# A change to a kernel

A Trainium2 kernel in Tile for eight cores. Each change is traced through the code before it is run; then its result is given, and at the end why.

## The inputs

From the reference program:

~~~python
kernel_name = 'mk_adaln_d1_jaxref_r8_604416'
~~~

The reference program's inputs, by name, type and shape, before any split over the cores:

~~~text
L0_attn_x: bfloat16 [32, 256, 128]
L0_attn_w_qkv: bfloat16 [384, 128]
L0_attn_b_qkv: bfloat16 [384]
L0_attn_w1_write: bfloat16 [64, 128]
L0_attn_w2_write: bfloat16 [64, 128]
L0_attn_w1_read: bfloat16 [64, 128]
L0_attn_w2_read: bfloat16 [64, 128]
L0_attn_w_out: bfloat16 [128, 128]
L0_attn_b_out: bfloat16 [128]
L0_attn_decay_logits: bfloat16 [16]
L0_attn_bias_scale: bfloat16 [16]
L0_ffn_Wg: bfloat16 [128, 8]
L0_ffn_W1: bfloat16 [8, 128, 256]
L0_ffn_W2: bfloat16 [8, 128, 256]
L0_ffn_W3: bfloat16 [8, 256, 128]
L0_c: bfloat16 [32, 128]
L0_wmod: bfloat16 [128, 768]
~~~

## The kernel

This version passes the check below.

~~~python
from concourse import mybir
import concourse.bass as bass
A = mybir.AluOpType
AF = mybir.ActivationFunctionType
AX = mybir.AxisListType
F = mybir.dt.float32
BF = mybir.dt.bfloat16
HF = mybir.dt.float16
SH = ("core_a", "core_b", "hbm")
def input_shard_spec():
    return {"L0_attn_x": (SH, None, None), "L0_c": (SH, None)}
def bcast(ap, axis, n):
    ap = ap.unsqueeze(axis)
    shape = list(ap.shape)
    shape[axis] = n
    return ap.to_broadcast(shape)
def kernel(tc, ins, outs):
    nc = tc.nc
    V, S, G, T = nc.vector, nc.scalar, nc.gpsimd, nc.tensor
    NB = 4
    x_d = ins["L0_attn_x"]
    out_v = outs[0].rearrange("(r b) (p n) d -> b p r (n d)", r=8, n=2)
    from contextlib import ExitStack
    with ExitStack() as es:
        cp = es.enter_context(tc.sbuf_pool(name="const", bufs=1))
        wk = es.enter_context(tc.sbuf_pool(name="work", bufs=2))
        big = es.enter_context(tc.sbuf_pool(name="big", bufs=3))
        dr = es.enter_context(tc.tile_pool(name="dram", bufs=1, space=bass.MemoryType.DRAM))
        x = cp.tile([128, NB, 2, 128], BF, name="x")
        def load_x(eng, b0, b1):
            eng.dma_start(out=x[:, b0:b1].rearrange("p b n d -> p b (n d)"), in_=x_d[b0:b1].rearrange("b (p n) d -> p b (n d)", n=2))
        c_sb = cp.tile([4, 128], BF, name="c_sb")
        wmod = cp.tile([128, 768], BF, name="wmod")
        wT = cp.tile([128, 6, 128], BF, name="wT")
        load_x(nc.sync, 0, 1)
        S.dma_start(out=c_sb[:], in_=ins["L0_c"][:, :])
        S.dma_start(out=wmod[:], in_=ins["L0_wmod"][:, :])
        nc.sync.dma_start_transpose(wT[:, 0:3, :].rearrange("p s o -> p (s o)").unsqueeze(1), ins["L0_attn_w_qkv"][:, :])
        for i, nm in enumerate(["w1_read", "w2_read", "w1_write", "w2_write"]):
            nc.sync.dma_start_transpose(wT[:, 3 + i // 2, 64 * (i % 2):64 * (i % 2) + 64].unsqueeze(1), ins["L0_attn_" + nm][:, :])
        S.preload_act_table_set("natural_log_exp_and_others")
        load_x(nc.sync, 1, 4)
        dl = cp.tile([128, 2, 16], BF, name="dl")
        nc.sync.dma_start(out=dl[:, 0, :], in_=ins["L0_attn_decay_logits"][:].partition_broadcast(128))
        nc.sync.dma_start(out=dl[:, 1, :], in_=ins["L0_attn_bias_scale"][:].partition_broadcast(128))
        bq = cp.tile([128, 384], BF, name="bq")
        G.memset(bq[:], 0.0)
        nc.sync.dma_start(out=bq[0:1, :], in_=ins["L0_attn_b_qkv"][:].unsqueeze(0))
        nc.sync.dma_start_transpose(wT[:, 5:6, :], ins["L0_attn_w_out"][:, :])
        bout = cp.tile([1, 128], BF, name="bout")
        nc.sync.dma_start(out=bout[:], in_=ins["L0_attn_b_out"][:].unsqueeze(0))
        wg = cp.tile([128, 8], BF, name="wg")
        nc.sync.dma_start(out=wg[:], in_=ins["L0_ffn_Wg"][:, :])
        w1 = cp.tile([128, 8, 256], BF, name="w1")
        w2 = cp.tile([128, 8, 256], BF, name="w2")
        w3 = cp.tile([128, 8, 2, 128], BF, name="w3")
        nc.sync.dma_start(out=w1[:], in_=ins["L0_ffn_W1"].rearrange("e d h -> d e h"))
        nc.sync.dma_start(out=w2[:], in_=ins["L0_ffn_W2"].rearrange("e d h -> d e h"))
        nc.sync.dma_start(out=w3[:].rearrange("p e k d -> p (e k) d"), in_=ins["L0_ffn_W3"].rearrange("e (k p) d -> p (e k) d", p=128))
        ident = cp.tile([128, 128], BF, name="ident")
        G.memset(ident[:], 1.0)
        G.affine_select(ident[:], ident[:], pattern=[[1, 128]], compare_op=A.is_equal, fill=0.0, base=0, channel_multiplier=-1)
        identh = cp.tile([128, 128], HF, name="identh")
        epst = cp.tile([128, 1], F, name="epst")
        V.memset(epst[:], 1e-5)
        row0 = cp.tile([128, 128], HF, name="row0")
        V.memset(row0[:], 0.0)
        V.memset(row0[0:1, :], 1.0)
        pos = cp.tile([128, 2], F, name="pos")
        G.iota(pos[:], pattern=[[128, 2]], base=-128, channel_multiplier=1, allow_small_or_imprecise_dtypes=True)
        qtok = [cp.tile([128, 2, 2112], BF, name=f"qtok{i}") for i in range(2)]
        ktok = [cp.tile([128, 2, 8, 128], BF, name=f"ktok{i}") for i in range(2)]
        K2 = [cp.tile([128, 8, 128], BF, name=f"K2_{i}") for i in range(2)]
        vtok = [cp.tile([128, 2, 16, 9], HF, name=f"vtok{b}") for b in range(NB)]
        hT = [cp.tile([128, 257], HF, name=f"hT{b}") for b in range(NB)]
        msk = cp.tile([128, 2, 64], BF, name="msk")
        G.memset(msk[:], 0.0)
        G.memset(msk[:, 1, 0:31], 1.0)
        G.affine_select(msk[:, 0, 0:31], msk[:, 0, 0:31], pattern=[[-4, 31]], compare_op=A.is_ge, fill=-1e36, base=-4, channel_multiplier=1)
        G.affine_select(msk[:, 1, 0:31], msk[:, 1, 0:31], pattern=[[-4, 31]], compare_op=A.is_ge, fill=0.0, base=-4, channel_multiplier=1)
        for j in range(4):
            G.affine_select(msk[:, 0, 31:63], msk[:, 0, 31:63], pattern=[[-4, 32]], compare_op=A.not_equal, fill=2.0 ** (-34 * (j - 2)), base=-j, channel_multiplier=1)
            G.affine_select(msk[:, 1, 31:63], msk[:, 1, 31:63], pattern=[[-4, 32]], compare_op=A.not_equal, fill=-2.0 ** (17 + 34 * (j - 2)), base=-j, channel_multiplier=1)
        def fill_tok(i):
            E = V if i == 0 else G
            E.memset(qtok[i][:].rearrange("p k x -> p (k x)").bitcast(F), 0.0)
            E.memset(ktok[i][:].rearrange("p k i x -> p (k i x)").bitcast(F), 0.0)
            for kb in range(2):
                V.tensor_copy(qtok[i][:, kb, 0:2048].rearrange("p (h x) -> p h x", x=128)[:, :, 64:128], bcast(msk[:, 0], 1, 16))
                V.tensor_copy(ktok[i][:, kb, :, 64:128], bcast(msk[:, 1], 1, 8))
        fill_tok(0)
        for i in range(2):
            V.memset(K2[i][64:128].rearrange("p i x -> p (i x)").bitcast(F), 0.0)
        for b in range(NB):
            G.memset(vtok[b][:, :, :, 8:9], 1.0)
            V.memset(hT[b][:, 0:1], 0.0)
        fill_tok(1)
        sel4 = cp.tile([4, 4, 128], F, name="sel4")
        G.memset(sel4[:], 1.0)
        G.affine_select(sel4[:], sel4[:], pattern=[[1, 4], [0, 128]], compare_op=A.is_equal, fill=0.0, base=0, channel_multiplier=-1)
        tieb = cp.tile([128, 8], F, name="tieb")
        G.iota(tieb[:], pattern=[[1, 8]], base=0, channel_multiplier=0, allow_small_or_imprecise_dtypes=True)
        gbo = cp.tile([128, NB, 128], HF, name="gbo")
        G.memset(gbo[:], 0.0)
        x1 = [cp.tile([128, 2, 128], F, name=f"x1_{b}") for b in range(NB)]
        h2T = [cp.tile([128, 256], HF, name=f"h2T{b}") for b in range(NB)]
        hw = [cp.tile([128, 8, 256], BF, name=f"hw{b}") for b in range(NB)]
        ys = [cp.tile([128, 256], BF, name=f"ys{b}") for b in range(NB)]
        ev = [cp.tile([128, 8, 256], BF, name=f"ev{b}") for b in range(NB)]
        gab = cp.tile([128, NB, 2, 128], F, name="gab")
        wo = cp.tile([128, NB, 128], HF, name="wo")
        mod = cp.tile([128, 6, 4], F, name="mod")
        wqkvT = cp.tile([128, 384], BF, name="wqkvT")
        wl = cp.tile([128, 2, 2, 6, 16], BF, name="wl")
        fac = cp.tile([128, 2, 2, 16], F, name="fac")
        wmf = cp.tile([128, 768], F, name="wmf")
        scT = cp.tile([128, 4], F, name="scT")
        with tc.psum_pool(name="psA", bufs=1) as ps:
            def mt(shape, dt, name, tag="p"):
                return ps.tile(shape, dt, name=name, tag=tag, bufs={"p": 2, "z": 1}[tag])
            def stats(src, mv, n):
                st = wk.tile([128, n, 6], F, name="st", bufs=3)
                for i in range(n):
                    V.bn_stats(st[:, i, :], src[:, i, :])
                    V.bn_aggr(mv[:, i, :], st[:, i, :])
            def rstd(mv, rs, nm):
                S.activation(rs, mv[:, :, 1], AF.Ln, bias=epst[:])
                S.activation(rs, rs, AF.Exp, scale=-0.5)
                V.scalar_tensor_tensor(nm, mv[:, :, 0], -1.0, rs, op0=A.mult, op1=A.mult)
            xn = [cp.tile([128, 2, 128], HF, name=f"xn{b}") for b in range(NB)]
            mv1 = cp.tile([128, NB, 2, 2], F, name="mv1")
            rs1 = cp.tile([128, NB, 2], F, name="rs1")
            nm1 = cp.tile([128, NB, 2], F, name="nm1")
            def norm1(b0, b1):
                for b in range(b0, b1):
                    stats(x[:, b], mv1[:, b], 2)
                rstd(mv1[:, b0:b1].rearrange("p b n s -> p (b n) s"), rs1[:, b0:b1].rearrange("p b n -> p (b n)"), nm1[:, b0:b1].rearrange("p b n -> p (b n)"))
                for b in range(b0, b1):
                    for n in range(2):
                        (V if b == 0 else G).tensor_scalar(xn[b][:, n, :], x[:, b, n, :], rs1[:, b, n:n + 1], nm1[:, b, n:n + 1], op0=A.mult, op1=A.add)
            norm1(0, 1)
            ctp = mt([128, 4], BF, "ctp")
            T.transpose(ctp[:], c_sb[:], ident[0:4, 0:4])
            ce = cp.tile([128, 4], F, name="ce")
            S.activation(ce[:], ctp[:], AF.Exp, scale=-1.0)
            V.tensor_scalar_add(ce[:], ce[:], 1.0)
            V.reciprocal(ce[:], ce[:])
            V.tensor_tensor(scT[:], ctp[:], ce[:], op=A.mult)
            S.copy(wmf[:, 0:256], wmod[:, 0:256])
            mp = mt([128, 6, 4], F, "mp", "z")
            for j in (0, 1):
                T.matmul(mp[:, j, :], lhsT=wmf[:, j * 128:(j + 1) * 128], rhs=scT[:], start=True, stop=True)
            V.tensor_copy(mod[:, 0, :], mp[:, 0, :])
            V.tensor_scalar_add(mod[:, 1, :], mp[:, 1, :], 1.0)
            V.tensor_scalar_mul(wqkvT[:, 0:128], wT[:, 0, :], 8 ** -0.5)
            V.tensor_copy(wqkvT[:, 128:384], wT[:, 1:3, :].rearrange("p a b -> p (a b)"))
            for rw in range(2):
                src = wT[:, 3 + rw, :].rearrange("p (w h c) -> p w c h", w=2, c=4)
                for w in range(2):
                    V.tensor_copy(wl[:, rw, w, 0:4, :], src[:, w])
                    V.tensor_copy(wl[:, rw, w, 4:6, :], src[:, w, 1:3, :])
            V.tensor_scalar_mul(bq[0:1, 0:128], bq[0:1, 0:128], 8 ** -0.5)
            lnd = cp.tile([128, 16], F, name="lnd")
            S.activation(lnd[:], dl[:, 0, :], AF.Exp, scale=-1.0)
            S.activation(lnd[:], lnd[:], AF.Ln, bias=1.0)
            arg = cp.tile([128, 2, 2, 16], F, name="arg")
            for kb in range(2):
                V.tensor_scalar(arg[:, kb, 0, :], lnd[:], pos[:, kb:kb + 1], -1.0, op0=A.mult, op1=A.mult)
                V.tensor_scalar(arg[:, kb, 1, :], lnd[:], pos[:, kb:kb + 1], None, op0=A.mult)
            S.activation(fac[:], arg[:], AF.Exp)
            V.tensor_tensor(fac[:, :, 0, :], fac[:, :, 0, :], bcast(dl[:, 1, :], 1, 2), op=A.mult)
            def late_setup():
                V.tensor_copy(identh[:], ident[:])
                V.tensor_scalar_mul(tieb[:], tieb[:], -1e-6)
                S.copy(wmf[:, 256:768], wmod[:, 256:768])
                yield
                for j in (3, 4):
                    T.matmul(mp[:, j, :], lhsT=wmf[:, j * 128:(j + 1) * 128], rhs=scT[:], start=True, stop=True)
                V.tensor_copy(mod[:, 3, :], mp[:, 3, :])
                V.tensor_scalar_add(mod[:, 4, :], mp[:, 4, :], 1.0)
                yield
                gp = mt([4, 2, 128], F, "gp", "z")
                for i, j in enumerate((2, 5)):
                    T.matmul(gp[:, i, :], lhsT=scT[:], rhs=wmf[:, j * 128:(j + 1) * 128], start=True, stop=True)
                gm = cp.tile([4, 2, 128], F, name="gm")
                gs = cp.tile([4, 2, 128], F, name="gs")
                gv = cp.tile([4, 2, 128], F, name="gv")
                V.tensor_scalar(gs[:], gp[:], 0.0, 2.0, op0=A.is_ge, op1=A.mult)
                V.tensor_copy(gv[:], gp[:])
                V.scalar_tensor_tensor(gm[:], gv[:], -1.0, gv[:], op0=A.mult, op1=A.max)
                V.tensor_scalar_max(gm[:], gm[:], 0.25)
                V.scalar_tensor_tensor(gm[:], gs[:], -1.0, gm[:], op0=A.add, op1=A.mult)
                yield
                for h in range(2):
                    gbp = mt([128, 2, 2, 128], F, "gbp", "z")
                    for b in range(2):
                        T.matmul(gbp[:, b].rearrange("p a d -> p (a d)"), lhsT=sel4[:, 2 * h + b, :], rhs=gm[:].rearrange("p a d -> p (a d)"), start=True, stop=True)
                    S.copy(gab[:, 2 * h:2 * h + 2], gbp[:])
                    yield
                G.tensor_tensor(gbo[0:1], gab[0:1, :, 0, :], bcast(bout[:], 1, NB), op=A.mult)
                G.tensor_tensor(wo[:], gab[:, :, 0, :], bcast(wT[:, 5, :], 1, NB), op=A.mult)
                yield
            res = {}
            def q_(v, o):
                return v[..., o:o + 8]
            def phase_p(b):
                E = V if b == 0 else G
                xp = mt([128, 256], F, "xp")
                xpv = xp[:].rearrange("p (q n) -> p n q", n=2)
                for n in range(2):
                    T.matmul(xpv[:, n, :], lhsT=xn[b][:, n, :], rhs=ident[:], start=True, stop=True)
                V.tensor_scalar(hT[b][:, 1:257], xp[:], mod[:, 1, b:b + 1], mod[:, 0, b:b + 1], op0=A.mult, op1=A.add)
                yield
                q, k, v = qtok[b % 2], ktok[b % 2], vtok[b]
                P = wk.tile([128, 2, 6, 2, 2, 16], BF, name="P")
                qkv = wk.tile([128, 2, 384], F, name="qkv")
                for kb in range(2):
                    cur = hT[b][:, 1 + 128 * kb:129 + 128 * kb]
                    prv = hT[b][:, 128 * kb:128 + 128 * kb]
                    pb = mt([128, 2, 6, 2, 16], F, "pb")
                    pbv = pb[:].rearrange("p w c r h -> p (w c) r h")
                    T.matmul(pbv[:, :, 0, :], lhsT=cur, rhs=wl[:, 0].rearrange("p w c h -> p (w c h)"), start=True, stop=True)
                    T.matmul(pbv[:, 6:12, 1, :], lhsT=cur, rhs=wl[:, 1, 1].rearrange("p c h -> p (c h)"), start=True, stop=True)
                    T.matmul(pbv[:, 0:6, 1, :], lhsT=prv, rhs=wl[:, 1, 0].rearrange("p c h -> p (c h)"), start=True, stop=True)
                    S.copy(P[:].rearrange("p w c k r h -> p (w c) k (r h)")[:, :, kb, :], pbv.rearrange("p w r h -> p w (r h)"))
                    pa = mt([128, 384], F, "pa")
                    T.matmul(pa[:], lhsT=cur, rhs=wqkvT[:], start=True, stop=False)
                    T.matmul(pa[:], lhsT=row0[:], rhs=bq[:], start=False, stop=True)
                    V.tensor_copy(qkv[:, kb, :], pa[:]) if kb == 0 else S.copy(qkv[:, kb, :], pa[:])
                    yield
                qf = qkv[:, :, 0:128].rearrange("p k (h e) -> p k h e", e=8)
                kf = qkv[:, :, 128:256].rearrange("p k (h e) -> p k h e", e=8)
                p1 = P[:, 0].rearrange("p c k r h -> p c (k r h)")
                p2 = P[:, 1].rearrange("p c k r h -> p c (k r h)")
                L = wk.tile([128, 6, 64], BF, name="L")
                Y = wk.tile([128, 6, 64], BF, name="Y")
                V.tensor_tensor(L[:, 0:3], bcast(p1[:, 0], 1, 3), p2[:, 1:4], op=A.mult)
                V.tensor_tensor(L[:, 3:6], p1[:, 2:5], p2[:, 3:6], op=A.mult)
                G.tensor_tensor(Y[:, 0:3], p1[:, 1:4], bcast(p2[:, 0], 1, 3), op=A.mult)
                E.tensor_tensor(Y[:, 3:6], p1[:, 3:6], p2[:, 2:5], op=A.mult)
                V.tensor_tensor(L[:], L[:], Y[:], op=A.subtract)
                E.tensor_tensor(Y[:], L[:], L[:], op=A.mult)
                qv = q[:].rearrange("p k (w y) -> p k w y", w=2)[:, :, :, 0:1024].rearrange("p k w (i x) -> p k w i x", x=128)
                kv = k[:, :, :, 0:64].rearrange("p k i (w x) -> p k w i x", w=2)
                q5 = qkv[:, :, 0:128].rearrange("p k (w i e) -> p k w i e", w=2, e=8)
                k5 = qkv[:, :, 128:256].rearrange("p k (w i e) -> p k w i e", w=2, e=8)
                for kb in range(2):
                    for r in range(2):
                        G.tensor_copy(q_(qv[:, kb], 8 * r), q5[:, kb])
                        G.tensor_copy(q_(kv[:, kb], 16 * r), k5[:, kb])
                    E.tensor_tensor(q_(qv[:, kb], 16), q5[:, kb], q_(qv[:, kb], 0), op=A.subtract)
                    E.tensor_tensor(q_(kv[:, kb], 8), k5[:, kb], q_(kv[:, kb], 0), op=A.subtract)
                ss = wk.tile([128, 64], F, name="ss")
                V.tensor_reduce(ss[:], Y[:].rearrange("p c m -> p m c"), axis=AX.X, op=A.add)
                V.tensor_scalar_max(ss[:], ss[:], 1e-24)
                S.activation(ss[:], ss[:], AF.Ln)
                S.activation(ss[:], ss[:], AF.Exp, scale=-0.5)
                g = wk.tile([128, 2, 2, 16], F, name="g")
                V.tensor_tensor(g[:].rearrange("p k r h -> p (k r h)"), ss[:], fac[:].rearrange("p k r h -> p (k r h)"), op=A.mult)
                Lv = L[:].rearrange("p c (k r w i) -> p k r w i c", k=2, r=2, w=2)
                gv_ = g[:].rearrange("p k r (w i) -> p k r w i", w=2)
                for kb in range(2):
                    V.tensor_tensor(qv[:, kb, :, :, 24:30], Lv[:, kb, 0], bcast(gv_[:, kb, 0], 3, 6), op=A.mult)
                    V.tensor_tensor(kv[:, kb, :, :, 24:27], Lv[:, kb, 1, :, :, 3:6], bcast(gv_[:, kb, 1], 3, 3), op=A.mult)
                    V.tensor_tensor(kv[:, kb, :, :, 27:30], Lv[:, kb, 1, :, :, 0:3], bcast(gv_[:, kb, 1], 3, 3), op=A.mult)
                qk = wk.tile([128, 2, 16, 8], F, name="qk")
                V.tensor_tensor(qk[:], qf, kf, op=A.mult)
                V.tensor_copy(v[:, :, :, 0:8], qkv[:, :, 256:384].rearrange("p k (h e) -> p k h e", e=8))
                pd = wk.tile([128, 32], F, name="pd")
                V.tensor_reduce(pd[:], qk[:].rearrange("p k h e -> p (k h) e"), axis=AX.X, op=A.add)
                S.activation(pd[:], pd[:], AF.Exp)
                vd = wk.tile([128, 32, 9], BF, name="vd")
                G.tensor_tensor(vd[:], v[:].rearrange("p k h e -> p (k h) e"), bcast(pd[:], 2, 9), op=A.mult)
                Q = wk.tile([128, 2, 16, 128], BF, name="Q")
                K = wk.tile([128, 2, 8, 128], BF, name="K")
                res[b] = (Q, K, vd)
                nc.sync.dma_start_transpose(K[:, 0], k[:, 0].rearrange("p i x -> p (i x)"))
                nc.sync.dma_start_transpose(Q[:, 0, 0:8], q[:, 0, 0:1024])
                nc.sync.dma_start_transpose(Q[:, 0, 8:16], q[:, 0, 1024:2048])
                nc.scalar.dma_start(out=K2[b % 2][0:64], in_=K[0:64, 0])
                nc.sync.dma_start_transpose(Q[:, 1], q[:, 1, 0:2048])
                nc.sync.dma_start_transpose(K[:, 1], k[:, 1].rearrange("p i x -> p (i x)"))
                yield
            def phase_a(b):
                Q, K, vd = res[b]
                op = ps.tile([128, 2, 16, 9], F, name="op", tag="op", bufs=1)
                res[b] = op
                v = vtok[b]
                pend = []
                def pv(pt, ty, h0):
                    kb, qb = ((0, 0), (0, 1), (1, 1))[ty]
                    for m in range(8):
                        h = h0 + m
                        T.matmul(op[:, qb, h, :], lhsT=pt[:, m, :], rhs=v[:, kb, h, :], start=False, stop=ty == 2 and h == 15, skip_group_check=True)
                for ty in range(3):
                    kb, qb = ((0, 0), (0, 1), (1, 1))[ty]
                    ks = K2[b % 2] if ty == 1 else K[:, kb]
                    for h0 in (0, 8):
                        u = ps.tile([128, 8, 128], F, name="su", tag="su", bufs=2)
                        for m in range(8):
                            T.matmul(u[:, m, :], lhsT=ks[:, m, :], rhs=Q[:, qb, h0 + m, :], start=m % 4 == 0, stop=m % 4 == 3, skip_group_check=True)
                        pt = big.tile([128, 8, 128], BF, name="pt", bufs=4)
                        S.activation(pt[:].rearrange("p m q -> p (m q)"), u[:].rearrange("p m q -> p (m q)"), AF.Exp)
                        pend.append((pt, ty, h0))
                        if ty == 0 and h0 == 0:
                            T.matmul(op[:].rearrange("p k h e -> p (k h e)"), lhsT=ident[:], rhs=vd[:].rearrange("p m e -> p (m e)"), start=True, stop=False, skip_group_check=True)
                        while len(pend) > 1:
                            pv(*pend.pop(0))
                        yield
                pv(*pend.pop(0))
            def phase_z(b):
                op = res[b]
                om = op[:].rearrange("p k h e -> p (k h) e")
                rc = wk.tile([128, 32], F, name="rc")
                V.reciprocal(rc[:], om[:, :, 8])
                o = wk.tile([128, 2, 128], HF, name="o")
                V.tensor_tensor(o[:].rearrange("p k (h e) -> p (k h) e", e=8), om[:, :, 0:8], bcast(rc[:], 2, 8), op=A.mult)
                yield
                to = mt([128, 2, 128], HF, "to", "z")
                for kb in range(2):
                    T.transpose(to[:, kb, :], o[:, kb, :], identh[:])
                oT = wk.tile([128, 256], HF, name="oT")
                V.tensor_copy(oT[:], to[:].rearrange("p k t -> p (k t)"))
                yield
                wp = mt([128, 2, 128], F, "wp", "z")
                for n in range(2):
                    T.matmul(wp[:, n, :], lhsT=row0[:], rhs=gbo[:, b, :], start=True, stop=False)
                    T.matmul(wp[:, n, :], lhsT=oT[:].rearrange("p (q n) -> p n q", n=2)[:, n, :], rhs=wo[:, b, :], start=False, stop=True)
                V.tensor_tensor(x1[b][:], wp[:], x[:, b], op=A.add)
                mv = wk.tile([128, 2, 2], F, name="mv")
                rs = wk.tile([128, 2], F, name="rs")
                nm = wk.tile([128, 2], F, name="nm")
                stats(x1[b], mv, 2)
                rstd(mv, rs[:], nm[:])
                xn2 = wk.tile([128, 2, 128], HF, name="xn2")
                for n in range(2):
                    (V if b == NB - 1 else G).tensor_scalar(xn2[:, n, :], x1[b][:, n, :], rs[:, n:n + 1], nm[:, n:n + 1], op0=A.mult, op1=A.add)
                yield
                th = mt([128, 2, 128], HF, "th", "z")
                for n in range(2):
                    T.transpose(th[:, n, :], xn2[:, n, :], identh[:])
                V.tensor_scalar(h2T[b][:], th[:].rearrange("p n t -> p (n t)"), mod[:, 4, b:b + 1], mod[:, 3, b:b + 1], op0=A.mult, op1=A.add)
                yield
                lp = mt([128, 2, 8], F, "lp", "z")
                for n in range(2):
                    T.matmul(lp[:, n, :], lhsT=h2T[b][:, 128 * n:128 * n + 128], rhs=wg[:], start=True, stop=True)
                lg = wk.tile([128, 2, 8], F, name="lg")
                V.tensor_tensor(lg[:], lp[:], bcast(tieb[:], 1, 2), op=A.add)
                mx = wk.tile([128, 2, 8], F, name="mx")
                for n in range(2):
                    V.max(mx[:, n, :], lg[:, n, :])
                keep = wk.tile([128, 2, 8], F, name="keep")
                ex = wk.tile([128, 2, 8], F, name="ex")
                V.tensor_tensor(keep[:], lg[:], mx[:, :, 1:2].to_broadcast([128, 2, 8]), op=A.is_ge)
                V.tensor_tensor(ex[:], lg[:], mx[:, :, 0:1].to_broadcast([128, 2, 8]), op=A.subtract)
                S.activation(ex[:], ex[:], AF.Exp)
                V.tensor_tensor(ex[:], ex[:], keep[:], op=A.mult)
                sm = wk.tile([128, 2], F, name="sm")
                V.tensor_reduce(sm[:], ex[:], axis=AX.X, op=A.add)
                V.reciprocal(sm[:], sm[:])
                cw = wk.tile([128, 2, 8], BF, name="cw")
                V.tensor_tensor(cw[:], ex[:], bcast(sm[:], 2, 8), op=A.mult)
                yield
                tcw = mt([8, 2, 128], BF, "tcw", "z")
                for n in range(2):
                    T.transpose(tcw[:, n, :], cw[:, n, :], ident[:])
                cwT = wk.tile([8, 256], BF, name="cwT")
                V.tensor_copy(cwT[:], tcw[:].rearrange("p n t -> p (n t)"))
                cd = dr.tile([8, 256], BF, name=f"cd{b}")
                nc.sync.dma_start(out=cd[:], in_=cwT[:])
                wb = big.tile([128, 8, 256], BF, name="wb", bufs=2)
                nc.sync.dma_start(out=wb[:].rearrange("p e t -> p (e t)"), in_=cd[:].rearrange("e t -> (e t)").partition_broadcast(128))
                E = G if b < NB - 1 else V
                E.tensor_tensor(hw[b][:, 0:4], wb[:, 0:4], bcast(h2T[b][:], 1, 4), op=A.mult)
                V.tensor_tensor(hw[b][:, 4:8], wb[:, 4:8], bcast(h2T[b][:], 1, 4), op=A.mult)
                yield
            from itertools import chain
            def drive(main, bg, per):
                for _ in main:
                    for _ in range(per):
                        if next(bg, 0) is None:
                            continue
                for _ in bg:
                    pass
            norm1(1, 4)
            drive(phase_p(0), phase_p(1), 1)
            drive(phase_a(0), chain(late_setup(), phase_p(2)), 2)
            drive(phase_a(1), chain(phase_z(0), phase_p(3)), 2)
            drive(phase_a(2), phase_z(1), 1)
            drive(phase_a(3), phase_z(2), 1)
            for _ in phase_z(3):
                pass
        with tc.psum_pool(name="psM", bufs=1, reuse_waits="tile") as ps, \
                tc.collective(replica_groups=[list(range(8))], shared_outs=[e[:] for e in ev], sems=NB) as cc:
            for b in range(NB):
                yp = ps.tile([128, 2, 128], F, name="yp", tag="yp", bufs=2)
                for e in range(8):
                    u = ps.tile([128, 2, 256], F, name="u", tag="u", bufs=3)
                    v = ps.tile([128, 2, 256], F, name="v", tag="v", bufs=3)
                    for m in range(2):
                        T.matmul(u[:, m, :], lhsT=w1[:, e, 128 * m:128 * m + 128], rhs=h2T[b][:], start=True, stop=True)
                    for m in range(2):
                        T.matmul(v[:, m, :], lhsT=w2[:, e, 128 * m:128 * m + 128], rhs=hw[b][:, e, :], start=True, stop=True)
                    su = wk.tile([128, 2, 256], BF, name="silu", bufs=3)
                    S.activation(su[:], u[:], AF.Silu)
                    hh = wk.tile([128, 2, 256], BF, name="hh", bufs=3)
                    V.tensor_tensor(hh[:], su[:], v[:], op=A.mult)
                    for n in range(2):
                        for m in range(2):
                            T.matmul(yp[:, n, :], lhsT=hh[:, m, 128 * n:128 * n + 128], rhs=w3[:, e, m, :], start=(e == 0 and n == 0 and m == 0), stop=(e == 7 and m == 1), skip_group_check=True)
                yt = wk.tile([128, 2, 128], F, name="yt")
                V.tensor_tensor(yt[:], yp[:], bcast(gab[:, b, 1, :], 1, 2), op=A.mult)
                V.tensor_tensor(ys[b][:].rearrange("p (n d) -> p n d", n=2), yt[:], x1[b][:], op=A.add)
                cc.remote_dma_broadcast_einops(ev[b][:], ys[b][:], remote_sem=cc.sems[b], repeat="R p f -> S p R f")
            for b in range(NB):
                cc.wait_inc(cc.sems[b], 16, acquire=[ev[b][:]])
                nc.sync.dma_start(out=out_v[b], in_=ev[b][:])
~~~

## The check

Each version is built for the chip and then run in the instruction-level simulator with its race detector on. The run must end, and the outputs must be finite and agree with the reference within bounds. A version can fail by a data race, a semaphore race, a deadlock, NaN or inf, wrong values, a read of memory that it has not written, or a refusal by the build. The simulator fills memory that was never written with NaN and refuses most reads of bytes that still belong to an earlier tile. Tile gives a tile its slot at its first write; tiles of one tag take their slots in the order in which the code first writes them, while other ready work may be reordered; a deadlock over slots is found when the kernel is built. The race detector takes semaphore waits and drains, with what follows from them, as order. Queue order serves between TensorE's matmuls and transposes, except in the row-tile case below; on another engine it does not order a compute instruction's write after an earlier compute instruction's read, whatever the distance. It also counts as data races, when nothing orders them, two engines on one PSUM bank and 32-partition quadrant, reads included; two matmuls from different row tiles of one tiling mode into one bank and quadrant; and two Pool instructions in which different Q7 cores both read or both write the same 16 partitions, the cores being counted from each operand's start partition. A wait on an engine's compute instruction covers its earlier compute instructions. Most reads of SBUF or PSUM bytes last written under another tensor's name are refused, padding included.

## Change 1, to the kernel above

~~~diff
--- before.py
+++ after.py
@@ -31,77 +31,33 @@
             eng.dma_start(out=x[:, b0:b1].rearrange("p b n d -> p b (n d)"), in_=x_d[b0:b1].rearrange("b (p n) d -> p b (n d)", n=2))
         c_sb = cp.tile([4, 128], BF, name="c_sb")
         wmod = cp.tile([128, 768], BF, name="wmod")
-        wT = cp.tile([128, 6, 128], BF, name="wT")
+        wraw = cp.tile([128, 5, 128], BF, name="wraw")
         load_x(nc.sync, 0, 1)
         S.dma_start(out=c_sb[:], in_=ins["L0_c"][:, :])
+        nc.sync.dma_start(out=wraw[:, 0:3, :], in_=ins["L0_attn_w_qkv"].rearrange("(s p) d -> p s d", p=128))
         S.dma_start(out=wmod[:], in_=ins["L0_wmod"][:, :])
-        nc.sync.dma_start_transpose(wT[:, 0:3, :].rearrange("p s o -> p (s o)").unsqueeze(1), ins["L0_attn_w_qkv"][:, :])
         for i, nm in enumerate(["w1_read", "w2_read", "w1_write", "w2_write"]):
-            nc.sync.dma_start_transpose(wT[:, 3 + i // 2, 64 * (i % 2):64 * (i % 2) + 64].unsqueeze(1), ins["L0_attn_" + nm][:, :])
+            (nc.sync if i % 2 else S).dma_start(out=wraw[64 * (i % 2):64 * (i % 2) + 64, 3 + i // 2, :], in_=ins["L0_attn_" + nm][:, :])
         S.preload_act_table_set("natural_log_exp_and_others")
         load_x(nc.sync, 1, 4)
+        bq = cp.tile([128, 384], BF, name="bq")
+        V.memset(bq[:], 0.0)
+        nc.sync.dma_start(out=bq[0:1, :], in_=ins["L0_attn_b_qkv"][:].unsqueeze(0))
         dl = cp.tile([128, 2, 16], BF, name="dl")
         nc.sync.dma_start(out=dl[:, 0, :], in_=ins["L0_attn_decay_logits"][:].partition_broadcast(128))
         nc.sync.dma_start(out=dl[:, 1, :], in_=ins["L0_attn_bias_scale"][:].partition_broadcast(128))
-        bq = cp.tile([128, 384], BF, name="bq")
-        G.memset(bq[:], 0.0)
-        nc.sync.dma_start(out=bq[0:1, :], in_=ins["L0_attn_b_qkv"][:].unsqueeze(0))
-        nc.sync.dma_start_transpose(wT[:, 5:6, :], ins["L0_attn_w_out"][:, :])
-        bout = cp.tile([1, 128], BF, name="bout")
-        nc.sync.dma_start(out=bout[:], in_=ins["L0_attn_b_out"][:].unsqueeze(0))
-        wg = cp.tile([128, 8], BF, name="wg")
-        nc.sync.dma_start(out=wg[:], in_=ins["L0_ffn_Wg"][:, :])
-        w1 = cp.tile([128, 8, 256], BF, name="w1")
-        w2 = cp.tile([128, 8, 256], BF, name="w2")
-        w3 = cp.tile([128, 8, 2, 128], BF, name="w3")
-        nc.sync.dma_start(out=w1[:], in_=ins["L0_ffn_W1"].rearrange("e d h -> d e h"))
-        nc.sync.dma_start(out=w2[:], in_=ins["L0_ffn_W2"].rearrange("e d h -> d e h"))
-        nc.sync.dma_start(out=w3[:].rearrange("p e k d -> p (e k) d"), in_=ins["L0_ffn_W3"].rearrange("e (k p) d -> p (e k) d", p=128))
         ident = cp.tile([128, 128], BF, name="ident")
         G.memset(ident[:], 1.0)
         G.affine_select(ident[:], ident[:], pattern=[[1, 128]], compare_op=A.is_equal, fill=0.0, base=0, channel_multiplier=-1)
-        identh = cp.tile([128, 128], HF, name="identh")
         epst = cp.tile([128, 1], F, name="epst")
         V.memset(epst[:], 1e-5)
         row0 = cp.tile([128, 128], HF, name="row0")
         V.memset(row0[:], 0.0)
         V.memset(row0[0:1, :], 1.0)
-        pos = cp.tile([128, 2], F, name="pos")
-        G.iota(pos[:], pattern=[[128, 2]], base=-128, channel_multiplier=1, allow_small_or_imprecise_dtypes=True)
-        qtok = [cp.tile([128, 2, 2112], BF, name=f"qtok{i}") for i in range(2)]
-        ktok = [cp.tile([128, 2, 8, 128], BF, name=f"ktok{i}") for i in range(2)]
-        K2 = [cp.tile([128, 8, 128], BF, name=f"K2_{i}") for i in range(2)]
-        vtok = [cp.tile([128, 2, 16, 9], HF, name=f"vtok{b}") for b in range(NB)]
         hT = [cp.tile([128, 257], HF, name=f"hT{b}") for b in range(NB)]
-        msk = cp.tile([128, 2, 64], BF, name="msk")
-        G.memset(msk[:], 0.0)
-        G.memset(msk[:, 1, 0:31], 1.0)
-        G.affine_select(msk[:, 0, 0:31], msk[:, 0, 0:31], pattern=[[-4, 31]], compare_op=A.is_ge, fill=-1e36, base=-4, channel_multiplier=1)
-        G.affine_select(msk[:, 1, 0:31], msk[:, 1, 0:31], pattern=[[-4, 31]], compare_op=A.is_ge, fill=0.0, base=-4, channel_multiplier=1)
-        for j in range(4):
-            G.affine_select(msk[:, 0, 31:63], msk[:, 0, 31:63], pattern=[[-4, 32]], compare_op=A.not_equal, fill=2.0 ** (-34 * (j - 2)), base=-j, channel_multiplier=1)
-            G.affine_select(msk[:, 1, 31:63], msk[:, 1, 31:63], pattern=[[-4, 32]], compare_op=A.not_equal, fill=-2.0 ** (17 + 34 * (j - 2)), base=-j, channel_multiplier=1)
-        def fill_tok(i):
-            E = V if i == 0 else G
-            E.memset(qtok[i][:].rearrange("p k x -> p (k x)").bitcast(F), 0.0)
-            E.memset(ktok[i][:].rearrange("p k i x -> p (k i x)").bitcast(F), 0.0)
-            for kb in range(2):
-                V.tensor_copy(qtok[i][:, kb, 0:2048].rearrange("p (h x) -> p h x", x=128)[:, :, 64:128], bcast(msk[:, 0], 1, 16))
-                V.tensor_copy(ktok[i][:, kb, :, 64:128], bcast(msk[:, 1], 1, 8))
-        fill_tok(0)
-        for i in range(2):
-            V.memset(K2[i][64:128].rearrange("p i x -> p (i x)").bitcast(F), 0.0)
         for b in range(NB):
-            G.memset(vtok[b][:, :, :, 8:9], 1.0)
             V.memset(hT[b][:, 0:1], 0.0)
-        fill_tok(1)
-        sel4 = cp.tile([4, 4, 128], F, name="sel4")
-        G.memset(sel4[:], 1.0)
-        G.affine_select(sel4[:], sel4[:], pattern=[[1, 4], [0, 128]], compare_op=A.is_equal, fill=0.0, base=0, channel_multiplier=-1)
-        tieb = cp.tile([128, 8], F, name="tieb")
-        G.iota(tieb[:], pattern=[[1, 8]], base=0, channel_multiplier=0, allow_small_or_imprecise_dtypes=True)
-        gbo = cp.tile([128, NB, 128], HF, name="gbo")
-        G.memset(gbo[:], 0.0)
+        identh = cp.tile([128, 128], HF, name="identh")
         x1 = [cp.tile([128, 2, 128], F, name=f"x1_{b}") for b in range(NB)]
         h2T = [cp.tile([128, 256], HF, name=f"h2T{b}") for b in range(NB)]
         hw = [cp.tile([128, 8, 256], BF, name=f"hw{b}") for b in range(NB)]
@@ -109,12 +65,14 @@
         ev = [cp.tile([128, 8, 256], BF, name=f"ev{b}") for b in range(NB)]
         gab = cp.tile([128, NB, 2, 128], F, name="gab")
         wo = cp.tile([128, NB, 128], HF, name="wo")
+        woT = cp.tile([128, 128], BF, name="woT")
         mod = cp.tile([128, 6, 4], F, name="mod")
         wqkvT = cp.tile([128, 384], BF, name="wqkvT")
         wl = cp.tile([128, 2, 2, 6, 16], BF, name="wl")
         fac = cp.tile([128, 2, 2, 16], F, name="fac")
-        wmf = cp.tile([128, 768], F, name="wmf")
+        wmf = cp.tile([128, 2, 128], F, name="wmf")
         scT = cp.tile([128, 4], F, name="scT")
+        scb = cp.tile([128, 4], BF, name="scb")
         with tc.psum_pool(name="psA", bufs=1) as ps:
             def mt(shape, dt, name, tag="p"):
                 return ps.tile(shape, dt, name=name, tag=tag, bufs={"p": 2, "z": 1}[tag])
@@ -122,11 +80,8 @@
                 st = wk.tile([128, n, 6], F, name="st", bufs=3)
                 for i in range(n):
                     V.bn_stats(st[:, i, :], src[:, i, :])
+                for i in range(n):
                     V.bn_aggr(mv[:, i, :], st[:, i, :])
-            def rstd(mv, rs, nm):
-                S.activation(rs, mv[:, :, 1], AF.Ln, bias=epst[:])
-                S.activation(rs, rs, AF.Exp, scale=-0.5)
-                V.scalar_tensor_tensor(nm, mv[:, :, 0], -1.0, rs, op0=A.mult, op1=A.mult)
             xn = [cp.tile([128, 2, 128], HF, name=f"xn{b}") for b in range(NB)]
             mv1 = cp.tile([128, NB, 2, 2], F, name="mv1")
             rs1 = cp.tile([128, NB, 2], F, name="rs1")
@@ -134,7 +89,11 @@
             def norm1(b0, b1):
                 for b in range(b0, b1):
                     stats(x[:, b], mv1[:, b], 2)
-                rstd(mv1[:, b0:b1].rearrange("p b n s -> p (b n) s"), rs1[:, b0:b1].rearrange("p b n -> p (b n)"), nm1[:, b0:b1].rearrange("p b n -> p (b n)"))
+                rs, nm = rs1[:, b0:b1].rearrange("p b n -> p (b n)"), nm1[:, b0:b1].rearrange("p b n -> p (b n)")
+                mv = mv1[:, b0:b1].rearrange("p b n s -> p (b n) s")
+                S.activation(rs, mv[:, :, 1], AF.Ln, bias=epst[:])
+                S.activation(rs, rs, AF.Exp, scale=-0.5)
+                V.scalar_tensor_tensor(nm, mv[:, :, 0], -1.0, rs, op0=A.mult, op1=A.mult)
                 for b in range(b0, b1):
                     for n in range(2):
                         (V if b == 0 else G).tensor_scalar(xn[b][:, n, :], x[:, b, n, :], rs1[:, b, n:n + 1], nm1[:, b, n:n + 1], op0=A.mult, op1=A.add)
@@ -145,21 +104,64 @@
             S.activation(ce[:], ctp[:], AF.Exp, scale=-1.0)
             V.tensor_scalar_add(ce[:], ce[:], 1.0)
             V.reciprocal(ce[:], ce[:])
+            V.tensor_tensor(scb[:], ctp[:], ce[:], op=A.mult)
             V.tensor_tensor(scT[:], ctp[:], ce[:], op=A.mult)
-            S.copy(wmf[:, 0:256], wmod[:, 0:256])
             mp = mt([128, 6, 4], F, "mp", "z")
-            for j in (0, 1):
-                T.matmul(mp[:, j, :], lhsT=wmf[:, j * 128:(j + 1) * 128], rhs=scT[:], start=True, stop=True)
-            V.tensor_copy(mod[:, 0, :], mp[:, 0, :])
-            V.tensor_scalar_add(mod[:, 1, :], mp[:, 1, :], 1.0)
-            V.tensor_scalar_mul(wqkvT[:, 0:128], wT[:, 0, :], 8 ** -0.5)
-            V.tensor_copy(wqkvT[:, 128:384], wT[:, 1:3, :].rearrange("p a b -> p (a b)"))
+            for j in (0, 1, 3, 4):
+                T.matmul(mp[:, j, :], lhsT=wmod[:, j * 128:(j + 1) * 128], rhs=scb[:], start=True, stop=True)
+            mpv = mp[:].rearrange("p (a j) b -> p a j b", a=2)
+            mov = mod[:].rearrange("p (a j) b -> p a j b", a=2)
+            V.tensor_copy(mov[:, :, 0, :], mpv[:, :, 0, :])
+            V.tensor_scalar_add(mov[:, :, 1, :], mpv[:, :, 1, :], 1.0)
+            tl = mt([128, 2, 128], BF, "tl")
+            for i in range(2):
+                T.transpose(tl[:, i, :], wraw[:, 3 + i, :], ident[:])
+            tp = mt([128, 3, 128], BF, "tp")
+            for i in range(3):
+                T.transpose(tp[:, i, :], wraw[:, i, :], ident[:])
             for rw in range(2):
-                src = wT[:, 3 + rw, :].rearrange("p (w h c) -> p w c h", w=2, c=4)
+                src = tl[:, rw, :].rearrange("p (w h c) -> p w c h", w=2, c=4)
                 for w in range(2):
-                    V.tensor_copy(wl[:, rw, w, 0:4, :], src[:, w])
-                    V.tensor_copy(wl[:, rw, w, 4:6, :], src[:, w, 1:3, :])
+                    (S.copy if rw else V.tensor_copy)(wl[:, rw, w, 0:4, :], src[:, w])
+                    (S.copy if rw else V.tensor_copy)(wl[:, rw, w, 4:6, :], src[:, w, 1:3, :])
+            S.mul(wqkvT[:, 0:128], tp[:, 0, :], 8 ** -0.5)
+            S.copy(wqkvT[:, 128:384], tp[:, 1:3, :].rearrange("p a b -> p (a b)"))
             V.tensor_scalar_mul(bq[0:1, 0:128], bq[0:1, 0:128], 8 ** -0.5)
+            qtok = [cp.tile([128, 2, 2112], BF, name=f"qtok{i}") for i in range(2)]
+            ktok = [cp.tile([128, 2, 8, 128], BF, name=f"ktok{i}") for i in range(2)]
+            K2 = [cp.tile([128, 8, 128], BF, name=f"K2_{i}") for i in range(2)]
+            vtok = [cp.tile([128, 2, 16, 9], HF, name=f"vtok{b}") for b in range(NB)]
+            msk = cp.tile([128, 2, 64], BF, name="msk")
+            pos = cp.tile([128, 2], F, name="pos")
+            G.iota(pos[:], pattern=[[128, 2]], base=-128, channel_multiplier=1, allow_small_or_imprecise_dtypes=True)
+            G.memset(msk[:], 0.0)
+            G.memset(msk[:, 1, 0:31], 1.0)
+            G.affine_select(msk[:, 0, 0:31], msk[:, 0, 0:31], pattern=[[-4, 31]], compare_op=A.is_ge, fill=-1e36, base=-4, channel_multiplier=1)
+            G.affine_select(msk[:, 1, 0:31], msk[:, 1, 0:31], pattern=[[-4, 31]], compare_op=A.is_ge, fill=0.0, base=-4, channel_multiplier=1)
+            for j in range(4):
+                G.affine_select(msk[:, 0, 31:63], msk[:, 0, 31:63], pattern=[[-4, 32]], compare_op=A.not_equal, fill=2.0 ** (-34 * (j - 2)), base=-j, channel_multiplier=1)
+                G.affine_select(msk[:, 1, 31:63], msk[:, 1, 31:63], pattern=[[-4, 32]], compare_op=A.not_equal, fill=-2.0 ** (17 + 34 * (j - 2)), base=-j, channel_multiplier=1)
+            def fill_tok(i):
+                for kb in range(2):
+                    qh = qtok[i][:, kb, 0:2048].rearrange("p (h x) -> p h x", x=128)
+                    G.memset(qh[:, :, 0:64].bitcast(F), 0.0)
+                    G.memset(ktok[i][:, kb, :, 0:64].bitcast(F), 0.0)
+                    V.tensor_copy(qh[:, :, 64:128], bcast(msk[:, 0], 1, 16))
+                    V.tensor_copy(ktok[i][:, kb, :, 64:128], bcast(msk[:, 1], 1, 8))
+            fill_tok(0)
+            for b in range(NB):
+                G.memset(vtok[b][:, :, :, 8:9], 1.0)
+            for i in range(2):
+                G.memset(K2[i][64:128].rearrange("p i x -> p (i x)").bitcast(F), 0.0)
+            bout = cp.tile([1, 128], BF, name="bout")
+            wg = cp.tile([128, 8], BF, name="wg")
+            w1 = cp.tile([128, 8, 256], BF, name="w1")
+            w2 = cp.tile([128, 8, 256], BF, name="w2")
+            w3 = cp.tile([128, 8, 2, 128], BF, name="w3")
+            gbo = cp.tile([128, NB, 128], HF, name="gbo")
+            tieb = cp.tile([128, 8], F, name="tieb")
+            mhalf = cp.tile([128, 2], F, name="mhalf")
+            euler = cp.tile([128, 2], F, name="euler")
             lnd = cp.tile([128, 16], F, name="lnd")
             S.activation(lnd[:], dl[:, 0, :], AF.Exp, scale=-1.0)
             S.activation(lnd[:], lnd[:], AF.Ln, bias=1.0)
@@ -170,18 +172,20 @@
             S.activation(fac[:], arg[:], AF.Exp)
             V.tensor_tensor(fac[:, :, 0, :], fac[:, :, 0, :], bcast(dl[:, 1, :], 1, 2), op=A.mult)
             def late_setup():
+                nc.sync.dma_start_transpose(woT[:].unsqueeze(1), ins["L0_attn_w_out"][:, :])
+                nc.sync.dma_start(out=bout[:], in_=ins["L0_attn_b_out"][:].unsqueeze(0))
+                nc.sync.dma_start(out=wg[:], in_=ins["L0_ffn_Wg"][:, :])
                 V.tensor_copy(identh[:], ident[:])
-                V.tensor_scalar_mul(tieb[:], tieb[:], -1e-6)
-                S.copy(wmf[:, 256:768], wmod[:, 256:768])
-                yield
-                for j in (3, 4):
-                    T.matmul(mp[:, j, :], lhsT=wmf[:, j * 128:(j + 1) * 128], rhs=scT[:], start=True, stop=True)
-                V.tensor_copy(mod[:, 3, :], mp[:, 3, :])
-                V.tensor_scalar_add(mod[:, 4, :], mp[:, 4, :], 1.0)
+                G.memset(mhalf[:], -0.5)
+                G.memset(euler[:], 2.718281828459045)
+                G.iota(tieb[:], pattern=[[1, 8]], base=0, channel_multiplier=0, allow_small_or_imprecise_dtypes=True)
+                G.tensor_scalar(tieb[:], tieb[:], -1e-6, 0.0, op0=A.mult, op1=A.add)
+                G.memset(gbo[:].bitcast(F), 0.0)
+                S.copy(wmf[:], wmod[:].rearrange("p (a j d) -> p a j d", a=2, j=3)[:, :, 2])
                 yield
                 gp = mt([4, 2, 128], F, "gp", "z")
-                for i, j in enumerate((2, 5)):
-                    T.matmul(gp[:, i, :], lhsT=scT[:], rhs=wmf[:, j * 128:(j + 1) * 128], start=True, stop=True)
+                for i in range(2):
+                    T.matmul(gp[:, i, :], lhsT=scT[:], rhs=wmf[:, i], start=True, stop=True)
                 gm = cp.tile([4, 2, 128], F, name="gm")
                 gs = cp.tile([4, 2, 128], F, name="gs")
                 gv = cp.tile([4, 2, 128], F, name="gv")
@@ -190,15 +194,15 @@
                 V.scalar_tensor_tensor(gm[:], gv[:], -1.0, gv[:], op0=A.mult, op1=A.max)
                 V.tensor_scalar_max(gm[:], gm[:], 0.25)
                 V.scalar_tensor_tensor(gm[:], gs[:], -1.0, gm[:], op0=A.add, op1=A.mult)
-                yield
-                for h in range(2):
-                    gbp = mt([128, 2, 2, 128], F, "gbp", "z")
-                    for b in range(2):
-                        T.matmul(gbp[:, b].rearrange("p a d -> p (a d)"), lhsT=sel4[:, 2 * h + b, :], rhs=gm[:].rearrange("p a d -> p (a d)"), start=True, stop=True)
-                    S.copy(gab[:, 2 * h:2 * h + 2], gbp[:])
-                    yield
+                gd = dr.tile([4, 256], F, name="gd")
+                nc.sync.dma_start(out=gd[:], in_=gm[:].rearrange("b a d -> b (a d)"))
+                nc.sync.dma_start(out=gab[:].rearrange("p b a d -> p (b a d)"), in_=gd[:].rearrange("b x -> (b x)").partition_broadcast(128))
+                yield
                 G.tensor_tensor(gbo[0:1], gab[0:1, :, 0, :], bcast(bout[:], 1, NB), op=A.mult)
-                G.tensor_tensor(wo[:], gab[:, :, 0, :], bcast(wT[:, 5, :], 1, NB), op=A.mult)
+                G.tensor_tensor(wo[:], gab[:, :, 0, :], bcast(woT[:], 1, NB), op=A.mult)
+                nc.sync.dma_start(out=w1[:], in_=ins["L0_ffn_W1"].rearrange("e d h -> d e h"))
+                nc.sync.dma_start(out=w2[:], in_=ins["L0_ffn_W2"].rearrange("e d h -> d e h"))
+                nc.sync.dma_start(out=w3[:].rearrange("p e k d -> p (e k) d"), in_=ins["L0_ffn_W3"].rearrange("e (k p) d -> p (e k) d", p=128))
                 yield
             res = {}
             def q_(v, o):
@@ -331,10 +335,12 @@
                 rs = wk.tile([128, 2], F, name="rs")
                 nm = wk.tile([128, 2], F, name="nm")
                 stats(x1[b], mv, 2)
-                rstd(mv, rs[:], nm[:])
+                G.tensor_scalar(rs[:], mv[:, :, 1], 1.0, 1e-5, op0=A.mult, op1=A.add)
+                G.tensor_tensor(rs[:], rs[:], mhalf[:], op=A.pow)
+                V.scalar_tensor_tensor(nm[:], mv[:, :, 0], -1.0, rs[:], op0=A.mult, op1=A.mult)
                 xn2 = wk.tile([128, 2, 128], HF, name="xn2")
                 for n in range(2):
-                    (V if b == NB - 1 else G).tensor_scalar(xn2[:, n, :], x1[b][:, n, :], rs[:, n:n + 1], nm[:, n:n + 1], op0=A.mult, op1=A.add)
+                    V.tensor_scalar(xn2[:, n, :], x1[b][:, n, :], rs[:, n:n + 1], nm[:, n:n + 1], op0=A.mult, op1=A.add)
                 yield
                 th = mt([128, 2, 128], HF, "th", "z")
                 for n in range(2):
@@ -349,17 +355,22 @@
                 mx = wk.tile([128, 2, 8], F, name="mx")
                 for n in range(2):
                     V.max(mx[:, n, :], lg[:, n, :])
-                keep = wk.tile([128, 2, 8], F, name="keep")
-                ex = wk.tile([128, 2, 8], F, name="ex")
-                V.tensor_tensor(keep[:], lg[:], mx[:, :, 1:2].to_broadcast([128, 2, 8]), op=A.is_ge)
-                V.tensor_tensor(ex[:], lg[:], mx[:, :, 0:1].to_broadcast([128, 2, 8]), op=A.subtract)
-                S.activation(ex[:], ex[:], AF.Exp)
-                V.tensor_tensor(ex[:], ex[:], keep[:], op=A.mult)
-                sm = wk.tile([128, 2], F, name="sm")
-                V.tensor_reduce(sm[:], ex[:], axis=AX.X, op=A.add)
-                V.reciprocal(sm[:], sm[:])
+                ed = wk.tile([128, 2], F, name="ed")
+                V.tensor_tensor(ed[:], mx[:, :, 1], mx[:, :, 0], op=A.subtract)
+                G.tensor_tensor(ed[:], euler[:], ed[:], op=A.pow)
+                k1 = wk.tile([128, 2, 8], F, name="k1")
+                k2 = wk.tile([128, 2, 8], F, name="k2")
+                V.tensor_tensor(k2[:], lg[:], mx[:, :, 1:2].to_broadcast([128, 2, 8]), op=A.is_ge)
+                V.tensor_tensor(k1[:], lg[:], mx[:, :, 0:1].to_broadcast([128, 2, 8]), op=A.is_ge)
+                wt = wk.tile([128, 3, 2], F, name="wt")
+                V.tensor_scalar_add(wt[:, 0], ed[:], 1.0)
+                V.reciprocal(wt[:, 0], wt[:, 0])
+                V.tensor_tensor(wt[:, 1], ed[:], wt[:, 0], op=A.mult)
+                V.tensor_tensor(wt[:, 2], wt[:, 0], wt[:, 1], op=A.subtract)
                 cw = wk.tile([128, 2, 8], BF, name="cw")
-                V.tensor_tensor(cw[:], ex[:], bcast(sm[:], 2, 8), op=A.mult)
+                V.tensor_tensor(k2[:], k2[:], bcast(wt[:, 1], 2, 8), op=A.mult)
+                V.tensor_tensor(k1[:], k1[:], bcast(wt[:, 2], 2, 8), op=A.mult)
+                V.tensor_tensor(cw[:], k1[:], k2[:], op=A.add)
                 yield
                 tcw = mt([8, 2, 128], BF, "tcw", "z")
                 for n in range(2):
@@ -382,36 +393,44 @@
                             continue
                 for _ in bg:
                     pass
+            def phase_m(b):
+                yp = mt([128, 2, 128], F, "yp")
+                prev = None
+                def wy(e, hh):
+                    for m in range(2):
+                        for n in range(2):
+                            T.matmul(yp[:, n, :], lhsT=hh[:, m, 128 * n:128 * n + 128], rhs=w3[:, e, m, :], start=(e == 0 and n == 0 and m == 0), stop=(e == 7 and m == 1), skip_group_check=True)
+                for e in range(8):
+                    u = ps.tile([128, 2, 2, 256], F, name="uv", tag="su", bufs=2)
+                    su = wk.tile([128, 2, 256], BF, name="silu", bufs=3)
+                    hh = wk.tile([128, 2, 256], BF, name="hh", bufs=3)
+                    for m in range(2):
+                        T.matmul(u[:, m, 0, :], lhsT=w1[:, e, 128 * m:128 * m + 128], rhs=h2T[b][:], start=True, stop=True)
+                        T.matmul(u[:, m, 1, :], lhsT=w2[:, e, 128 * m:128 * m + 128], rhs=hw[b][:, e, :], start=True, stop=True)
+                        S.activation(su[:, m], u[:, m, 0, :], AF.Silu)
+                        V.tensor_tensor(hh[:, m], su[:, m], u[:, m, 1, :], op=A.mult)
+                    if prev:
+                        wy(*prev)
+                    prev = (e, hh)
+                    yield
+                wy(*prev)
+                yt = wk.tile([128, 2, 128], F, name="yt")
+                V.tensor_tensor(yt[:], yp[:], bcast(gab[:, b, 1, :], 1, 2), op=A.mult)
+                V.tensor_tensor(ys[b][:].rearrange("p (n d) -> p n d", n=2), yt[:], x1[b][:], op=A.add)
+            drive(phase_p(0), iter(()), 1)
             norm1(1, 4)
-            drive(phase_p(0), phase_p(1), 1)
-            drive(phase_a(0), chain(late_setup(), phase_p(2)), 2)
+            fill_tok(1)
+            drive(phase_a(0), chain(phase_p(1), late_setup(), phase_p(2)), 3)
             drive(phase_a(1), chain(phase_z(0), phase_p(3)), 2)
             drive(phase_a(2), phase_z(1), 1)
             drive(phase_a(3), phase_z(2), 1)
-            for _ in phase_z(3):
-                pass
-        with tc.psum_pool(name="psM", bufs=1, reuse_waits="tile") as ps, \
-                tc.collective(replica_groups=[list(range(8))], shared_outs=[e[:] for e in ev], sems=NB) as cc:
-            for b in range(NB):
-                yp = ps.tile([128, 2, 128], F, name="yp", tag="yp", bufs=2)
-                for e in range(8):
-                    u = ps.tile([128, 2, 256], F, name="u", tag="u", bufs=3)
-                    v = ps.tile([128, 2, 256], F, name="v", tag="v", bufs=3)
-                    for m in range(2):
-                        T.matmul(u[:, m, :], lhsT=w1[:, e, 128 * m:128 * m + 128], rhs=h2T[b][:], start=True, stop=True)
-                    for m in range(2):
-                        T.matmul(v[:, m, :], lhsT=w2[:, e, 128 * m:128 * m + 128], rhs=hw[b][:, e, :], start=True, stop=True)
-                    su = wk.tile([128, 2, 256], BF, name="silu", bufs=3)
-                    S.activation(su[:], u[:], AF.Silu)
-                    hh = wk.tile([128, 2, 256], BF, name="hh", bufs=3)
-                    V.tensor_tensor(hh[:], su[:], v[:], op=A.mult)
-                    for n in range(2):
-                        for m in range(2):
-                            T.matmul(yp[:, n, :], lhsT=hh[:, m, 128 * n:128 * n + 128], rhs=w3[:, e, m, :], start=(e == 0 and n == 0 and m == 0), stop=(e == 7 and m == 1), skip_group_check=True)
-                yt = wk.tile([128, 2, 128], F, name="yt")
-                V.tensor_tensor(yt[:], yp[:], bcast(gab[:, b, 1, :], 1, 2), op=A.mult)
-                V.tensor_tensor(ys[b][:].rearrange("p (n d) -> p n d", n=2), yt[:], x1[b][:], op=A.add)
-                cc.remote_dma_broadcast_einops(ev[b][:], ys[b][:], remote_sem=cc.sems[b], repeat="R p f -> S p R f")
-            for b in range(NB):
-                cc.wait_inc(cc.sems[b], 16, acquire=[ev[b][:]])
-                nc.sync.dma_start(out=out_v[b], in_=ev[b][:])
+            drive(phase_z(3), phase_m(0), 1)
+            with tc.collective(replica_groups=[list(range(8))], shared_outs=[e[:] for e in ev], sems=NB) as cc:
+                for b in range(NB):
+                    if b:
+                        for _ in phase_m(b):
+                            pass
+                    cc.remote_dma_broadcast_einops(ev[b][:], ys[b][:], remote_sem=cc.sems[b], repeat="R p f -> S p R f")
+                for b in range(NB):
+                    cc.wait_inc(cc.sems[b], 16, acquire=[ev[b][:]])
+                    nc.sync.dma_start(out=out_v[b], in_=ev[b][:])
~~~

### Trace

1. The hunks in order.
- Loads: `wT` and its transposing DMAs give way to `wraw` [128,5,128], loaded plainly, except that of `L0_attn_w_out`, which now goes to `woT`. `bq` is cleared on V. FFN loads, `pos`, masks and token fills move later. `sel4` goes.
- Tiles: `woT` and `scb` are new, and `wmf` shrinks to [128,2,128].
- `stats` is split into two loops, and `rstd` is inlined in `norm1`.
- Modulation: matmuls take bf16 `wmod` and `scb` into `mp` (tag "z"). Transposes fill `tl` and `tp` (tag "p").
- Fills: `fill_tok` clears only halves 0:64. The `K2[i][64:128]` memset moves from V to G.
- `late_setup`: `mhalf`, `euler`, `tieb`, `gbo`, and `gab` through DRAM tile `gd`.
- `phase_z`: Pool `pow` replaces Ln/Exp, and the top-2 weights have a closed form.
- `phase_m` replaces the last PSUM pool, taking tags "su" and "p". The drive order changes and the collective opens later.

2. Weights. `wraw[:, 0:3, :]` takes "(s p) d -> p s d", and each w1-w2 pair fills partitions 0:64 and 64:128 of slot 3 or 4. All 128 partitions of slots 0 to 4 are written before `T.transpose(tl[:, i, :], wraw[:, 3 + i, :], ident[:])`. The transpose puts output o on the free axis, with w1 at 0:64 and w2 at 64:128, as `wT` held them. Outputs are bf16 with unit step and even runs, so each element lands in place. V reads `tl[:, 0]` while S reads `tl[:, 1]` in one bank; is that a collision? Both are one tile, and Tile orders two engines on one bank of a tensor. Closed.

3. Modulation. `mpv` splits six columns into a=2, j=3. Index 0 is columns 0 and 3, index 1 is columns 1 and 4, and all four are written by `for j in (0, 1, 3, 4)`. Columns 2 and 5 of `mod` are never read. `scb` costs about 2^-9 relative, while the gates keep fp32 `scT`. `wmf` picks j=2 of both halves, which are blocks 2 and 5, and `rhs=wmf[:, i]` matches.

4. Partial token clear. `qh[:, :, 0:64]` plus `qh[:, :, 64:128]` cover columns 0:2048, so 2048:2112 stay unwritten. Are they read? `qv` halves 2112 into 1056. Its last written field starts at 1056+896+24=1976 and ends at 1982. The transposes read `q[:, 0, 0:1024]`, `q[:, 0, 1024:2048]` and `q[:, 1, 0:2048]`. Nothing reaches 2048. `ktok` is covered by its two halves. Column 63 of `msk` is zero from the first memset.

5. `K2` memset. `G.memset(K2[i][64:128]...)` is a Pool write whose operand starts at partition 64. The check counts cores from the operand's start: core 0 writes 64–79, core 1 80–95, core 2 96–111 and core 3 112–127. Its neighbour in code is `G.memset(vtok[b][:, :, :, 8:9], 1.0)`, which starts at partition 0, so there core 4 writes 64–79 and core 7 writes 112–127. Different cores write the same 16 partitions in both instructions.

Does anything order the two? They touch different tiles, so there is no RAW, WAR or WAW edge, and Tile emits waits for tracked dependencies. Neither memset consumes another engine's result. The Trainium skill's GPSIMD page says consecutive Pool instructions are no barrier between the Q7 cores: a core starts the next as soon as its own share is done. Program order therefore does not close it.

Does the rule need shared bytes? As worded it names partitions, and it includes two reads, which cannot conflict by content. The passing version kept this memset on V, and every printed Pool compute operand there begins at partition 0. Whether Tile itself adds a wait for this pattern is not on the page. On the printed lines, the pair stands unordered.

6. Later Pool neighbours. `G.memset(mhalf[:], -0.5)` and the `G.iota` of `tieb` also start at 0 and write all partitions, so they have the same core mismatch with `K2` wherever no wait falls between. Operations such as `gbo[0:1]` start at partition 0 and agree on cores. Between the two `K2` memsets the cores agree.

7. Drive order. `phase_a(0)` runs with three background steps each: `phase_p(1)` is steps 1–4, `late_setup` 5–7 and `phase_p(2)` 8–11. Step 11 writes `K2[0]` after main trip 4, and `ty == 1` is read in trips 3 and 4, so the old values are read first. `Q` and `K` of b=2 want the slots of b=0, which trips 5 and 6 still read. Those matmuls do not depend on the new transposes, so other ready work proceeds and the slots free.

8. PSUM. "p" takes two banks, "z" one, "op" one and "su" two of two banks each: 8 in all. `uv` [2,2,256] fp32 is 4096 B, with m stepping exactly one bank. S reads `u[:, m, 0, :]`, and V reads the same bank afterwards because it needs `su[:, m]`.

In `wy` only e=0, m=0, n=0 sets start, which clears the bank's bits; n=1 then overwrites, and the rest accumulate. At e=3 the flags are off, and at e=7, m=1 stop is set. `prev` holds one `hh` of three slots.

9. Router and norm. `rs` is var+1e-5 raised to -0.5, so the base is positive. `mhalf` and `euler` are written in `late_setup`, before any `phase_z`. With r=e^(l2-l1), the top expert gets (w1-w2)+w2=w1 and the second gets w2, so the softmax over two is kept.

10. Gates and tail. `gd` is filled from `gm` as [4,256] and broadcast to `gab` in b, a, d order; Tile tracks the tile as it does `cd`. `woT`, `bout` and `wg` are loaded before use. Sends follow each `ys[b]`, and the waits of 16 are unchanged. Nothing fails here.

11. Weighing. Values, coverage, slots and banks hold. The one place that does not close is the Pool memset at start partition 64, next to full-height Pool memsets with no wait between them. It is met early in the run and is a data race by the check's core rule. The remaining doubt is a wait added by Tile that the page does not show. The forecast is a data race.

Verdict before the run: it fails with a data race (chance of passing: 42 in 100).

### Result

The version passed the check.

## Why change 1 passed

A near version read memory that it had not written, or went out of bounds:

~~~text
concourse.bass_interp.WorkerFailure: Worker process crashed during simulation: 1 (exit code 1), 2 (exit code 1), 3 (exit code 1), 4 (exit code 1), 5 (exit code 1), 6 (exit code 1), 7 (exit code 1), 8 (exit code 1)
Worker 1 raised RuntimeError: Attempt to read data for sbuf tensor qtok1_226 (id: 60) accessed memory that's partially uninitialized
(The other workers' errors are in this exception's `raised`, and on stderr.)
~~~

From that version to this one:

~~~diff
--- before.py
+++ after.py
@@ -173,5 +173,4 @@
             V.tensor_tensor(fac[:, :, 0, :], fac[:, :, 0, :], bcast(dl[:, 1, :], 1, 2), op=A.mult)
             def late_setup():
-                fill_tok(1)
                 nc.sync.dma_start_transpose(woT[:].unsqueeze(1), ins["L0_attn_w_out"][:, :])
                 nc.sync.dma_start(out=bout[:], in_=ins["L0_attn_b_out"][:].unsqueeze(0))
@@ -421,4 +420,5 @@
             drive(phase_p(0), iter(()), 1)
             norm1(1, 4)
+            fill_tok(1)
             drive(phase_a(0), chain(phase_p(1), late_setup(), phase_p(2)), 3)
             drive(phase_a(1), chain(phase_z(0), phase_p(3)), 2)
~~~

The easiest place to break is the first use of `qtok[1]`. `phase_p(b)` takes `qtok[b % 2]` and writes only some columns: `q_(qv[:, kb], 8 * r)`, offset 16, and `24:30`. The transposes then read whole ranges, such as `q[:, 0, 0:1024]`. Mask columns 64:128 of each block and the gaps come only from `fill_tok(1)`.

The background is `chain(phase_p(1), late_setup(), phase_p(2))`, and `chain` exhausts `phase_p(1)` first. In the near version `fill_tok(1)` opened `late_setup`, so it was issued after the four steps of `phase_p(1)`, whose last step holds those transposes. Tile orders accesses as the code issues them, so no earlier write could supply the bytes. The message names `qtok1_226` as "partially uninitialized"; the reader is likely a transpose of `q`, since the other read of it, `q_(qv[:, kb], 0)`, takes columns that the copies have written.

Here `fill_tok(1)` stands after `norm1(1, 4)` and before `drive(phase_a(0), ...)`, so its zeros and masks precede both the field writes and the transposes. `ktok[1]` is kept right by the same call. In the kernel before the change, both fills stood ahead of all phases. That reads of unwritten memory are refused comes from the check and the message.

The trace in hindsight. Step 5 went wrong in its conclusion, the forecast of a reported race; its count of the cores is right. It asked "Does the rule need shared bytes?" and held that the rule does not, so that a race would be reported without them: `K2[i][64:128]` and `vtok[b][:, :, :, 8:9]` are separate tiles of a `bufs=1` pool. It assumed that Tile orders nothing there, though it noted that a wait for this pattern was not shown. The pass shows only that this build raised no race; whether an added wait or the detector's treatment explains it is not shown, and the chip is not settled by it. The hazard of two cores on the same 16 partitions remains real on trn2. Step 6 repeats the claim for `mhalf` and `tieb`, and step 11 rests on it.

Step 4 counted the columns that `fill_tok` covers but not when it runs. Step 7 listed `phase_p(1)` as steps 1–4 and `late_setup` as 5–7, yet never placed `fill_tok(1)` before them. That line was the thing to check. The counts in steps 7 and 8 hold.

To carry over. When buffer fills are moved among chained generators, list the generator steps in issue order and check that each fill comes before the first whole-range read of that buffer, as well as that it covers the columns.
